# A change to a kernel

A Trainium2 kernel in raw Bass. Each change is traced through the code before it is run; then its result is given, and at the end why.

## The inputs

From the reference program:

~~~python
kernel_name = 'mk_seq_preln_d1_jaxref_r4_f01435'
_drawn_inputs = setup_inputs
def setup_inputs(seed: int=0):
    np.random.seed(seed)
    _w = jnp.asarray
    def _L0_attn_setup():
        import jax, jax.numpy as jnp
        import numpy as np
        BLOCK_H = 32
        BLOCK_W = 32
        N_FEAT = 1024
        K_FEAT = 1024
        key = jax.random.key(seed)
        k1, k2, k3 = jax.random.split(key, 3)
        data = jax.random.normal(k1, (4, 256, K_FEAT), dtype=jnp.float32)
        weight = jax.random.normal(k2, (N_FEAT, K_FEAT), dtype=jnp.float32) * 0.02
        nb, kb = (N_FEAT // BLOCK_H, K_FEAT // BLOCK_W)
        block_pattern = jax.random.randint(k3, (nb, kb), 0, 2, dtype=jnp.int32)
        mask = jnp.repeat(jnp.repeat(block_pattern, BLOCK_H, axis=0), BLOCK_W, axis=1)
        return {'data': data, 'weight': weight, 'mask': mask}
    _L0_attn_in = _L0_attn_setup()
    def _L0_ffn_setup():
        import jax, jax.numpy as jnp
        import numpy as np
        TOP_K = 2
        key = jax.random.key(seed)
        k0, k1, k2 = jax.random.split(key, 3)
        B, S, D, H, E = (4, 512, 1024, 1024, 8)
        sc = 1.0 / np.sqrt(D).astype(np.float32)
        x = jax.random.normal(k0, (B, S, D), dtype=jnp.float32)
        W_gate = jax.random.normal(k1, (D, E), dtype=jnp.float32) * sc
        b_gate = jnp.zeros((E,), dtype=jnp.float32)
        W_e = jax.random.normal(k2, (E, D, H), dtype=jnp.float32) * sc
        b_e = jnp.zeros((E, H), dtype=jnp.float32)
        return {'x': x, 'W_gate': W_gate, 'b_gate': b_gate, 'W_e': W_e, 'b_e': b_e}
    _L0_ffn_in = _L0_ffn_setup()
    _d = {'L0_attn_data': _L0_attn_in['data'], 'L0_attn_weight': _L0_attn_in['weight'], 'L0_attn_mask': _L0_attn_in['mask'], 'L0_ffn_W_gate': _L0_ffn_in['W_gate'], 'L0_ffn_b_gate': _L0_ffn_in['b_gate'], 'L0_ffn_W_e': _L0_ffn_in['W_e'], 'L0_ffn_b_e': _L0_ffn_in['b_e']}
    _x0 = _d['L0_attn_data']
    _d['L0_attn_data'] = jax.random.normal(jax.random.fold_in(jax.random.key(seed), 1), (4, 512, 1024), dtype=_x0.dtype)
    del _x0
    return _d
def setup_inputs(seed=0):
    import zlib
    import numpy as np
    out = dict(_drawn_inputs(seed))
    spreads = {'L0_ffn_b_gate': (0.0, 0.1), 'L0_ffn_b_e': (0.0, 0.1)}
    factors = {}
    for name, (base, spread) in spreads.items():
        noise = np.random.default_rng([zlib.crc32(name.encode()), seed]).standard_normal(out[name].shape)
        drawn = base * np.exp(spread * noise) if base else spread * noise
        out[name] = jnp.asarray(drawn.astype(out[name].dtype))
    for name, factor in factors.items():
        out[name] = (out[name] * factor).astype(out[name].dtype)
    return out
~~~

## The kernel

This version passes the check below. Parts that the changes do not touch are left out, as marked.

~~~python
from contextlib import ExitStack
import concourse.bass as bass
from concourse import mybir
F32 = mybir.dt.float32
F32R = mybir.dt.float32r
F16 = mybir.dt.float16
BF16 = mybir.dt.bfloat16
I32 = mybir.dt.int32
U16 = mybir.dt.uint16
ALU = mybir.AluOpType
ACT = mybir.ActivationFunctionType
AX = mybir.AxisListType
P = 128
# ... lines 14 to 17 left out
def build(nc, data, weight, w_gate, b_gate, w_e, b_e, data_t, weight_t, mask_blocks, out):
    N_TOK, D = data.shape
    N_EXP, _, H = w_e.shape
    KT = D // P
    NB = N_TOK // P
    HALF = 512
    NH = H // HALF
    NT = D // P
    SUB = 32
    NSUB = D // SUB
    JB = N_TOK // P
# ... lines 29 to 35 stand in the diff
    N_LATE = N_BLOCKS - EARLY
    LAST = N_BLOCKS - 1
    assert (SNAP + 1) * P * TOP_K >= EARLY * P * N_EXP and SNAP < NB - 3
    assert D == 1024 and H == D and weight.shape == (D, D) and NC == P and N_EXP == 8
    HD = D // 2
    N_QUART = 4
    QUARTER = D // N_QUART
    ctx = ExitStack()
    with ctx:
        x2_rows = nc.dram_tensor("x2_rows", (N_TOK, D), F32, kind="Internal").ap()
        x2_planes = nc.dram_tensor("x2_planes", (N_TOK, 2 * D), U16, kind="Internal").ap()
        cursor = [(nc.sbuf_base + 63) // 64 * 64]
        def at(name, shape, dt, offset):
            return nc.alloc_sbuf_tensor_at(name, shape, dt, offset=offset)
        def sb(name, shape, dt):
            size = 1
            for s in shape[1:]:
                size *= s
            size *= 2 if dt == F16 else 4
            t = at(name, shape, dt, cursor[0])
            cursor[0] += (size + 31) // 32 * 32
            return t
        slot_base = cursor[0]
        slots = sb("slots", [P, 2, 2, KT, H], F32R)
        slot_bytes = 2 * KT * H * 4
        w_stage = at("w_stage", [P, NT, D], F32, slot_base)
        mask_stage = at("mask_stage", [P, NT, D], I32, slot_base + NT * D * 4)
        row_stage = at("row_stage", [P, NT, D], F32, slot_base + NT * D * 4)
        w0_stage = at("w0_stage", [P, KT, H], F32, slot_base + slot_bytes // 2)
        wT = at("wT", [P, 2, KT, D], F32R, slot_base + slot_bytes)
        raw_offset = cursor[0]
        raw = sb("raw", [P, 2, H], F32)
        bias_offset = cursor[0]
        planes = [at("planes_even", [P, 2, D], U16, raw_offset), at("planes_odd", [P, 2, D], U16, bias_offset + H * 4)]
        bias_slot = sb("bias_slot", [P, 2, H], F32)
        xb = sb("xb", [P, 2, D], F32)
        xr_offset = cursor[0]
        xr = sb("xr", [P, 2, D], F32)
        xT = sb("xT", [P, 2, 2, KT, P], F32R)
        x2 = sb("x2", [P, 2, D], F32)
# ... lines 76 to 78 left out
        tri = sb("tri", [P, P], F16)
        ones16 = sb("ones16", [P, P], F16)
        lane = sb("lane", [P, P], F16)
        own = sb("own", [P, N_EXP], F32)
        first_col = sb("first_col", [P, 1], F32)
        tri_e = sb("tri_e", [P, N_EXP, N_EXP], F32)
        upto = sb("upto", [P, N_EXP], F32)
        eminus = sb("eminus", [P, 2], F32)
        spare = sb("spare", [P, 1], F32)
        half_neg = sb("half_neg", [P, 1], F32)
# ... lines 89 to 102 stand in the diff
        foldedT = sb("foldedT", [P, QUARTER], F32)
        blocks_k = sb("blocks_k", [P, KT, NSUB], BF16)
        blocks_n = sb("blocks_n", [P, KT, P // SUB], F16)
        share4 = sb("share4", [P, FIRST, N_EXP], F32)
        logit4 = sb("logit4", [P, FIRST, N_EXP], F32)
        rank4 = sb("rank4", [P, FIRST, N_EXP], F32)
        chosen4 = sb("chosen4", [P, FIRST, N_EXP], F16)
        chosen_tok4 = sb("chosen_tok4", [P, FIRST, N_EXP], F32)
        pos_i4 = sb("pos_i4", [P, FIRST, N_EXP], I32)
        pos_r4 = sb("pos_r4", [P, FIRST, N_EXP], I32)
        pos_j4 = sb("pos_j4", [P, FIRST, N_EXP], I32)
        assert cursor[0] <= rows_b_offset + D * 4
        cursor[0] = end
# ... lines 116 to 125 left out
        low_bits = sb("low_bits", [P, N_EXP], I32)
        high_bits = sb("high_bits", [P, N_EXP], I32)
        bg = sb("bg", [P, N_EXP], F32)
        st = sb("st", [P, 2, 6], F32)
        mv = sb("mv", [P, 2, 2], F32)
        rs = sb("rs", [P, 2], F32)
        share = sb("share", [P, N_EXP], F32)
        logit = sb("logit", [P, N_EXP], F32)
        gt = sb("gt", [P, N_EXP, N_EXP], F32)
        eq = sb("eq", [P, N_EXP, N_EXP], F32)
        rank = sb("rank", [P, N_EXP], F32)
        chosen = sb("chosen", [P, N_EXP], F16)
        chosen_tok = sb("chosen_tok", [P, 2, N_EXP], F32)
        count = sb("count", [P, N_EXP], F32)
# ... lines 140 to 146 stand in the diff
        rows_a_offset = cursor[0]
        rows_a = sb("rows_a", [P, D], F32)
        eq4 = at("eq4", [P, FIRST, N_EXP, N_EXP], F32, rows_a_offset)
        gt4 = at("gt4", [P, FIRST, N_EXP, N_EXP], F32, rows_a_offset + FIRST * N_EXP * N_EXP * 4)
        count_max = sb("count_max", [P, 1], F32)
        is_max = sb("is_max", [P, N_EXP], F32)
        best = sb("best", [P, 1], F32)
        first = sb("first", [P, N_EXP], F32)
        first_no = sb("first_no", [P, 1], F32)
        others = sb("others", [P, N_EXP], F32)
        expert_at = sb("expert_at", [P, N_EXP], I32)
# ... lines 158 to 160 left out
        order_row = sb("order_row", [P, N_EXP, JB], F16)
        order_col = sb("order_col", [P, 1], F32)
        ahead = sb("ahead", [P, P], F16)
# ... lines 164 to 168 left out
        tok_early = sb("tok_early", [P, EARLY], I32)
        end, cursor[0] = cursor[0], xr_offset
# ... lines 171 to 173 left out
        act_c16 = sb("act_c16", [P, 2], F16)
        queueT = sb("queueT", [P, P], F32)
        pick = sb("pick", [P, N_LATE], F32)
        meta_in = sb("meta_in", [P, N_LATE + N_EXP], F16)
        empty = sb("empty", [P, N_LATE], F32)
        tok_of = sb("tok_of", [P, N_LATE], I32)
        e_of = sb("e_of", [P, N_LATE], I32)
        slot_of = sb("slot_of", [P, N_LATE], I32)
        ready_of = sb("ready_of", [P, N_LATE], I32)
        through = sb("through", [P, N_EXP], I32)
        pace = sb("pace", [P, KT // 2, N_EXP - 1], I32)
# ... lines 185 to 194 stand in the diff
            if t < FIRST:
                return w_stage[:, 2 + t, cols]
            return (xr[:, 0, cols], x2T[:].rearrange("p k t -> p (k t)")[:, cols], xr[:, 1, cols])[t % 3]
        def uses_of(ring, t):
            return len([u for u in range(FIRST, t) if u % 3 == ring])
        def raw_t(t):
            place = {2: 0, 3: 1, 4: 6, 5: 7}.get(t)
            return xb[:, t % 2, :] if place is None else w_stage[:, place, :]
        spread = row_hot[:].rearrange("p e r -> p (e r)").rearrange("p (r q) -> p r q", q=P)
        sum_row = raw[:, 1, :]
# ... lines 205 to 232 left out
        def sem(name):
            return ctx.enter_context(nc.semaphore(name))
        def even_odd(name):
            return [sem(name + "_even"), sem(name + "_odd")]
        s_first, s_const, s_vconst = sem("s_first"), sem("s_const"), sem("s_vconst")
        s_wg, s_bg = sem("s_wg"), sem("s_bg")
        s_spare = sem("s_spare")
        s_w = [sem(f"s_w{r}") for r in range(NT)]
        s_m = [sem(f"s_m{r}") for r in range(NT)]
        l_x, l_raw, l_bias = (even_odd(n) for n in ("l_x", "l_raw", "l_bias"))
        l_x0 = [sem(f"l_x0_{t}") for t in range(FIRST + 2)]
        l_xr0 = [sem(f"l_xr0_{t}") for t in range(FIRST)]
        l_x1f = sem("l_x1f")
        s_r = [sem(f"s_r{r}") for r in range(NT)]
        l_xr, l_x1 = ([sem(f"{n}_{i}") for i in range(3)] for n in ("l_xr", "l_x1"))
        l_w0 = [sem(f"l_w0_{kt}") for kt in range(KT)]
        l_x2, l_add = (even_odd(n) for n in ("l_x2", "l_add"))
        l_gather = [sem(f"l_gather{i}") for i in range(3)]
        l_planes_in = even_odd("l_planes_in")
        c_sum, c_blocks, c_blocks_n, c_wlo = sem("c_sum"), sem("c_blocks"), sem("c_blocks_n"), sem("c_wlo")
        c_spread, c_spread_n, c_repeat = sem("c_spread"), sem("c_spread_n"), sem("c_repeat")
        c_masked, c_whi, c_rows = sem("c_masked"), sem("c_whi"), sem("c_rows")
        c_diag, c_sums, c_srow = sem("c_diag"), sem("c_sums"), sem("c_srow")
        c_cor, c_sown, c_shift = sem("c_cor"), sem("c_sown"), sem("c_shift")
        c_top4, c_place = sem("c_top4"), sem("c_place")
        c_mean1, c_sq1, c_t1, c_xhi, c_xlo = sem("c_mean1"), sem("c_sq1"), sem("c_t1"), sem("c_xhi"), sem("c_xlo")
        c_mm, c_res, c_st2, c_ln2 = sem("c_mm"), sem("c_res"), sem("c_st2"), sem("c_ln2")
        c_rs1, c_rs2 = sem("c_rs1"), sem("c_rs2")
        c_prep, c_part, c_fold, c_gw = sem("c_prep"), sem("c_part"), sem("c_fold"), sem("c_gw")
        c_fold_out, c_unfold = sem("c_fold_out"), sem("c_unfold")
        c_gate, c_gated, c_logit = sem("c_gate"), sem("c_gated"), sem("c_logit")
        c_top, c_pos, c_hot, c_ids, c_queue = sem("c_top"), sem("c_pos"), sem("c_hot"), sem("c_ids"), sem("c_queue")
        c_tab_d, c_tab_p = sem("c_tab_d"), sem("c_tab_p")
        c_hi0, c_lo0, c_split = sem("c_hi0"), sem("c_lo0"), sem("c_split")
        c_turn, c_rhi, c_rlo, c_half = sem("c_turn"), sem("c_rhi"), sem("c_rlo"), sem("c_half")
# ... lines 268 to 274 stand in the diff
        FIRST_KNOWN, FIRST_TOK = 4, 15
        HI0_AT = {10: (0,), 11: (1, 2), 12: (3,), 13: (4, 5), 14: (6,), 15: (7,)}
        GATHER_AT = NB - 2
        def by_dma(b):
            return b > EARLY + 2 and (b % 2 == 1 or b >= TAIL)
        def turns_of_pe(b):
            return len([c for c in range(1, b + 1) if not by_dma(c)])
# ... lines 282 to 291 stand in the diff
            return 3 if b % 2 == 1 else SPARE_RING
        def plane_rows_of(b):
            return len([c for c in range(1, b + 1) if by_dma(c) and c % 2 == b % 2])
# ... lines 295 to 302 stand in the diff
            return t - FIRST + 1
        def x_side(t):
            return psT[:, 0, :, :] if t == NB else raw_t(t).rearrange("p (k t) -> p k t", t=P)
        block = ctx.enter_context(nc.Block())
        NFIRST, NIDENT = 8, 5
        NCONST = 14
        NVCONST = 7
        WARM = (32, 24)
        PAIR = NT // NH
        @block.sync
        def _(eng):
            def load_x(t):
                if t in (2, 3, 4, 5):
                    eng.wait_ge(c_wlo, {2: 1, 3: 2, 4: 7, 5: 8}[t])
                elif t in (6, 7):
                    eng.wait_ge(c_xlo, t - 5)
                    eng.wait_ge(c_gate, t - 5)
                elif t >= 8:
                    eng.wait_ge(c_xlo, t - 1)
                    eng.wait_ge(c_gate, t - 1)
                landed = l_x0[t] if t < FIRST + 2 else l_x[t % 2]
                eng.dma_start(raw_t(t), data_t[t]).then_inc(landed, 16)
            def load_rows(t):
                if t < FIRST:
                    eng.wait_ge(c_wlo, 3 + t)
                elif t >= FIRST + 3:
                    eng.wait_ge(l_x1[t % 3], 16 * uses_of(t % 3, t))
                    eng.wait_ge(c_ln2, t - 2)
                landed = l_xr0[t] if t < FIRST else l_xr[t % 3]
                eng.dma_start(resid(t), data[t * P:(t + 1) * P, :]).then_inc(landed, 16)
# ... lines 333 to 348 left out
            def store_planes(t):
                eng.wait_ge(c_planes, t + 1)
# ... lines 351 to 386 left out
            def expert_of(place):
                return eng.value_load(expert_at[0:1, place:place + 1], min_val=0, max_val=N_EXP - 1)
# ... lines 389 to 410 left out
                eng.wait_ge(l_planes[p], 16 * (NB // 2))
            eng.wait_ge(c_sown, NH * (NB - FIRST))
            eng.wait_ge(c_sums, NH)
            eng.wait_ge(c_cor, NH * FIRST)
            for place in range(1, N_EXP):
                expert = expert_of(place)
                for kt in range(KT):
                    n = KT * (place - 1) + kt
                    if n >= 2:
                        eng.wait_ge(c_split, 2 * KT + 2 * (n - 1))
# ... lines 421 to 433 stand in the diff
                a, b = PASSES[i]
                for kt in range(KT):
                    last = eng.matmul(psum, xT[:, p, a, kt, :], moving(b, kt), start=(i == 0 and kt == 0 and not seeded),
                                      stop=(i == len(PASSES) - 1 and kt == KT - 1), skip_group_check=seeded)
                return last
            def products(psum, p, moving, seeded=False):
                for i in range(len(PASSES)):
                    last = one_pass(i, psum, p, moving, seeded)
                return last
            def w_half(n):
# ... lines 444 to 491 left out
            def enqueue(t):
# ... lines 493 to 495 left out
                for e in range(N_EXP):
                    last = eng.matmul(psQ[:, e * JB:(e + 1) * JB], row_hot[:, e, :], blk_tok[:, e, :],
                                      start=(t == 0 and e == 0), stop=(t == NB - 1), skip_group_check=True)
                last.then_inc(c_ids, 1)
# ... lines 500 to 511 left out
            def row_of_sums(n):
                eng.wait_ge(c_diag, PAIR * (n + 1))
                eng.wait_ge(c_res, NH + n + 1)
                eng.matmul(psT[:, 0, PAIR * n:PAIR * (n + 1), :].rearrange("p r n -> p (r n)"), ones[:],
                           diagonals[:, PAIR * n:PAIR * (n + 1), :].rearrange("p r n -> p (r n)"),
                           start=True, stop=True).then_inc(c_sums, 1)
            def gate(t):
# ... lines 519 to 522 left out
                for kt in range(KT):
                    q = kt % N_QUART
                    last = eng.matmul(psG[32 * q:32 * q + 32, 0:P], gates[:, kt, :], raw_t(t)[:, kt * P:(kt + 1) * P],
                                      start=(kt < N_QUART), stop=(kt >= KT - N_QUART))
                last.then_inc(c_gate, 1)
            def logits(t):
# ... lines 529 to 533 left out
                elif t > FIRST:
                    eng.wait_ge(c_top, TOP * (t - FIRST - 1) + 2)
                eng.matmul(psL4[:, t, :] if t < FIRST else psL, gated[:], fold, start=True, stop=True).then_inc(c_logit, 1)
# ... lines 537 to 635 left out
            last.then_inc(c_unfold, 1)
# ... lines 637 to 639 left out
            eng.matmul(psV, ones[:], fold_part[:], start=True, stop=True).then_inc(c_unfold, 1)
# ... lines 641 to 691 left out
            def transpose_rows(b):
                eng.wait_ge(l_gather[turns_of_pe(b) % 3], 16 * (turns_of_pe(b) // 3 + 1))
                if b == 0:
                    eng.wait_ge(c_sq1, NB)
                elif b == 1:
                    eng.wait_ge(c_xlo, NB + 1)
                elif b == 2:
                    eng.wait_ge(c_queue, 1)
                else:
                    eng.wait_ge(c_rhi, 2 * (b - 2))
                for kt in range(KT):
                    last = eng.transpose(psT[:, turn_bank(b), kt, :], rows_of(b, slice(kt * P, (kt + 1) * P)), ident[:])
                last.then_inc(c_t1 if b == 0 else c_turn, 1)
            eng.sem_inc(c_half, NH)
# ... lines 706 to 741 left out
            eng.wait_ge(c_rhi, 1)
# ... lines 743 to 754 left out
            for b in range(EARLY, N_BLOCKS):
                if b > EARLY and b + 1 < N_BLOCKS and not by_dma(b + 1):
                    transpose_rows(b + 1)
                s = eng.value_load(slot_of[0:1, b - EARLY:b - EARLY + 1], min_val=0, max_val=1)
                ready = eng.value_load(ready_of[0:1, b - EARLY:b - EARLY + 1], min_val=2 * KT, max_val=2 * KT * N_EXP)
                eng.wait_ge(c_rhi, 2 * b if by_dma(b) else 2 * b - 1)
                eng.wait_ge(c_split, ready)
                for n in range(NH):
                    cols = slice(n * HALF, (n + 1) * HALF)
# ... lines 764 to 773 left out
        def _(eng):
            def x_hi(t):
                if t == NB:
                    eng.wait_ge(c_t1, 1)
                elif t < FIRST + 2:
# ... lines 779 to 783 left out
                eng.activation(xT[:, t % 2, HI, :, :], x_side(t), ACT.Copy).then_inc(c_xhi, 1)
            def block_sums(c):
# ... lines 786 to 788 left out
                eng.activation(rows_a[:], mask_stage[:, c, :], ACT.Copy, accum_out=block_sum[:, c:c + 1]).then_inc(c_sum, 1)
# ... lines 790 to 792 left out
                eng.activation(blocks_k[:, c, :], diagonal[:], ACT.Copy, scale=block_sum[:, c:c + 1]).then_inc(c_blocks, 1)
            def w_hi(c):
                eng.wait_ge(c_masked, c + 1)
                eng.activation(wT[:, HI, c, :], w_stage[:, c, :], ACT.Copy).then_inc(c_whi, 1)
            def mean1(t):
# ... lines 798 to 807 left out
                eng.activation(junk(t), resid(t), ACT.Copy, scale=-1.0 / D, accum_out=minus_mean1[:, t:t + 1]).then_inc(c_mean1, 1)
# ... lines 809 to 817 left out
            def sum_diagonal(r):
                eng.wait_ge(c_rows, r + 1)
                eng.activation(diagonals[:, r, :], ident[:], ACT.Copy, scale=row_sum[:, r:r + 1]).then_inc(c_diag, 1)
            def copy_sums():
                eng.wait_ge(c_sums, NH)
                eng.activation(sum_row, psT[:, 0, :, :].rearrange("p k t -> p (k t)"), ACT.Copy).then_inc(c_srow, 1)
            def fold_out():
                eng.wait_ge(c_fold, 1)
                eng.activation(foldedT[:], psF, ACT.Copy).then_inc(c_fold_out, 1)
            def seed_mean(t, n):
# ... lines 828 to 831 left out
                eng.activation(psO[:, n, :], sum_row[:, n * HALF:(n + 1) * HALF], ACT.Copy,
                               scale=minus_mean1[:, t:t + 1]).then_inc(c_sown, 1)
            def gate_out(t):
                eng.wait_ge(c_gate, t + 1)
                if t > 0:
                    eng.wait_ge(c_logit, t)
                eng.activation(gated[:], psG[:, 0:P], ACT.Copy).then_inc(c_gated, 1)
            def split_planes(t):
# ... lines 840 to 842 left out
                elif t == 1:
                    eng.wait_ge(c_sums, NH)
                else:
                    eng.wait_ge(l_planes[t % 2], 16 * (t // 2))
                eng.activation(planes[t % 2][:], x2[:, t % 2, :].bitcast(U16).rearrange("p (d h) -> p h d", h=2), ACT.Copy).then_inc(c_planes, 1)
            def norm2(t):
                if t >= 2:
                    eng.wait_ge(l_x2[t % 2], 16 * (t // 2))
                    eng.wait_ge(c_planes, t - 1)
# ... lines 852 to 855 left out
            eng.activation(spread.rearrange("p r (g s) -> p (r g) s", s=SUB),
                           diagonal[:].unsqueeze(2).to_broadcast([P, NSUB, SUB]), ACT.Copy).then_inc(c_repeat, 1)
# ... lines 858 to 941 left out
            def seed_half(b, slot, n):
                cols = slice(n * HALF, (n + 1) * HALF)
# ... lines 944 to 951 left out
                eng.activation(psO[:, n, :], bias, ACT.Copy).then_inc(c_seed, 1)
            for i in range(LOOP, NB + 1):
# ... lines 954 to 966 left out
                if i < NB:
                    for kt in HI0_AT.get(i, ()):
                        eng.wait_ge(l_w0[kt], 16)
                        if kt == 0:
                            eng.wait_ge(l_x1f, 16 * FIRST)
                            eng.wait_ge(c_gate, FIRST + 2)
                            eng.wait_ge(c_xlo, FIRST + 2)
                            eng.wait_ge(c_ln2, FIRST)
                        eng.activation(slots[:, 0, HI, kt, :], w0_stage[:, kt, :], ACT.Copy).then_inc(c_hi0, 1)
                    gate_out(i)
                if i + 1 < NB:
                    stats1(i + 1)
                    seed_mean(i + 1, 0)
                if i < NB:
# ... lines 981 to 997 stand in the diff
            def rows_hi(b):
                eng.wait_ge(c_turn, turns_of_pe(b))
                if b >= 2:
                    eng.wait_ge(c_half, NH * b)
                else:
                    eng.wait_ge(c_mm, NH * NB)
                eng.activation(xT[:, b % 2, HI, :, :], psT[:, turn_bank(b), :, :], ACT.Copy).then_inc(c_rhi, 1)
                if b == 1:
                    eng.wait_ge(l_x1[1], 16 * uses_of(1, NB))
                else:
                    eng.wait_ge(c_rlo, b - 1)
                eng.activation(x2T[:], psT[:, turn_bank(b), :, :], ACT.Copy).then_inc(c_rhi, 1)
            def biases_of(b):
                if b < EARLY:
                    return None
                if b == EARLY:
                    eng.wait_ge(c_tab_d, 15)
                slot = eng.value_load(slot_of[0:1, b - EARLY:b - EARLY + 1], min_val=0, max_val=1)
# ... lines 1016 to 1022 stand in the diff
                    rows_hi(b + 1)
                if b + 1 < N_BLOCKS and by_dma(b + 1):
                    join_rows(b + 1)
                if b >= 2:
                    eng.wait_ge(l_add[b % 2], 16 * (b // 2))
                for n in range(NH):
                    eng.wait_ge(c_half, NH * (b + 1) + n + 1)
                    eng.activation(xb[:, b % 2, n * HALF:(n + 1) * HALF], psO[:, n, :], ACT.Relu,
                                   scale=1.0 / TOP_K).then_inc(c_out, 1)
                    if b + 1 < N_BLOCKS:
# ... lines 1033 to 1041 stand in the diff
        def _(eng):
            eng.wait_ge(s_first, NIDENT)
            eng.tensor_reduce(diagonal[:], ident[:].rearrange("p (q x) -> p x q", q=N_QUART), AX.X, ALU.add).then_inc(c_prep, 1)
            eng.memset(count[:], 0.0).then_inc(s_vconst, 1)
            eng.memset(two[:], float(TOP_K)).then_inc(s_vconst, 1)
            eng.memset(psF, 0.0).then_inc(s_vconst, 1)
            eng.memset(gates[:, :, 2 * N_EXP:], 0.0).then_inc(c_gw, 1)
            eng.wait_ge(s_const, NCONST - 1)
            eng.tensor_reduce(eminus[:, 0:1], upto[:], AX.X, ALU.add).then_inc(s_vconst, 1)
            eng.wait_ge(s_vconst, 4)
            eng.tensor_scalar(eminus[:, 1:2], eminus[:, 0:1], -1.0, 1.0, ALU.mult, ALU.add).then_inc(s_vconst, 1)
            eng.tensor_scalar(first_col[:], eminus[:, 0:1], float(P * JB), float(-P * JB * N_EXP), ALU.mult, ALU.add).then_inc(s_vconst, 1)
            eng.wait_ge(s_vconst, 6)
            eng.scalar_tensor_tensor(first_col[:], spare[:], float(P), first_col[:], ALU.mult, ALU.add).then_inc(s_vconst, 1)
            def stats2_half(t, n):
# ... lines 1057 to 1062 left out
                eng.bn_stats(st[:, n, :], resid(t, slice(n * HD, (n + 1) * HD))).then_inc(c_st2, 1)
# ... lines 1064 to 1072 left out
            def residual(t, n):
                cols = slice(n * HALF, (n + 1) * HALF)
# ... lines 1075 to 1079 left out
            def correct(t, n):
                cols = slice(n * HALF, (n + 1) * HALF)
# ... lines 1082 to 1087 left out
            def top2(t):
                g = group_of(t)
                base = TOP * (g - 1)
                eng.wait_ge(c_logit, t + 1)
# ... lines 1092 to 1120 left out
            def hots(t, pos_r, pos_j, toks):
                if t > 0:
                    eng.wait_ge(c_hot, HOT * t)
                    eng.wait_ge(c_ids, t)
                eng.tensor_tensor(blk_hot[:], lane[:, 0:JB].unsqueeze(1).to_broadcast([P, N_EXP, JB]),
                                  pos_j.unsqueeze(2).to_broadcast([P, N_EXP, JB]), ALU.is_equal).then_inc(c_hot, 1)
                eng.tensor_tensor(row_hot[:], lane[:].unsqueeze(1).to_broadcast([P, N_EXP, P]),
# ... lines 1128 to 1130 left out
            def take_places(t):
# ... lines 1132 to 1141 left out
                eng.tensor_tensor(pos_j[:], pos_i[:], high_bits[:], ALU.logical_shift_right).then_inc(c_place, 1)
# ... lines 1143 to 1148 left out
            def top2_first():
# ... lines 1150 to 1154 left out
                eng.wait_ge(c_logit, FIRST)
# ... lines 1156 to 1184 left out
            def places_first():
# ... lines 1186 to 1192 left out
                eng.tensor_tensor(pos_j4[:], pos_i4[:], high_bits[:].unsqueeze(1).to_broadcast(group4), ALU.logical_shift_right).then_inc(c_place, 1)
# ... lines 1194 to 1197 left out
            def read_queue():
                eng.wait_ge(c_ids, NB)
                eng.tensor_copy(queue[:], psQ).then_inc(c_queue, 1)
            def pick_first():
# ... lines 1202 to 1207 left out
                eng.scalar_tensor_tensor(first[:], lanes, float(-N_EXP), is_max[:], ALU.add, ALU.mult).then_inc(c_pick, 1)
# ... lines 1209 to 1211 left out
                eng.tensor_scalar(first_no[:], best[:], float(N_EXP), None, ALU.add).then_inc(c_first, 1)
# ... lines 1213 to 1219 left out
                eng.tensor_scalar(moved[:], first[:], first_no[:, 0:1], float(-JB), ALU.mult, ALU.mult).then_inc(c_first, 1)
                eng.wait_ge(c_first, 5)
                eng.scalar_tensor_tensor(moved[:, 0:1], first_no[:], float(JB), moved[:, 0:1], ALU.mult, ALU.add).then_inc(c_first, 1)
# ... lines 1223 to 1233 left out
                eng.tensor_scalar(late[:], order_col[:], float(EARLY), None, ALU.is_ge).then_inc(c_first, 1)
                eng.tensor_scalar(upto_place[:], lanes, float(N_EXP - 1), place[:, 0:1], ALU.subtract, ALU.is_ge).then_inc(c_first, 1)
            def early_tokens():
                eng.wait_ge(c_ids, SNAP + 1)
# ... lines 1238 to 1242 left out
                eng.tensor_scalar(tok_early[:], first_tok[:], -1.0, float(N_TOK), ALU.mult, ALU.add).then_inc(c_first, 1)
# ... lines 1244 to 1263 left out
            def gate_columns():
                eng.wait_ge(s_wg, 16)
                eng.tensor_reduce(wg_part[:], wg[:].rearrange("p k e -> p e k"), AX.X, ALU.add).then_inc(c_part, 1)
                eng.tensor_copy(gates[:, :, 0:N_EXP], wg[:]).then_inc(c_gw, 1)
            def fold_parts():
                eng.wait_ge(c_unfold, 1)
                folded = psU.rearrange("p (c q x) -> p q c x", q=N_QUART, x=32)[:, :, :, 0:N_EXP]
                eng.tensor_copy(gates[:, :, N_EXP:2 * N_EXP].rearrange("p (q c) e -> p q c e", q=N_QUART), folded).then_inc(c_gw, 1)
                eng.wait_ge(c_gw, 3)
                eng.tensor_reduce(fold_part[:], gates[:, :, N_EXP:2 * N_EXP].rearrange("p k e -> p e k"), AX.X, ALU.add).then_inc(c_part, 1)
            def fold_centre():
                eng.wait_ge(c_unfold, 2)
                eng.tensor_copy(wg_sum[:], psW).then_inc(c_gw, 1)
                eng.wait_ge(c_part, 2)
                eng.scalar_tensor_tensor(gates[:, :, N_EXP:2 * N_EXP], psV.unsqueeze(1).to_broadcast([P, KT, N_EXP]), -1.0 / D,
                                         gates[:, :, N_EXP:2 * N_EXP], ALU.mult, ALU.add).then_inc(c_gw, 1)
# ... lines 1280 to 1427 left out
            eng.scalar_tensor_tensor(tok_of[:], empty[:], float(N_TOK), psG[:, 64:64 + N_LATE], ALU.add, ALU.subtract).then_inc(c_tab_d, 1)
            eng.wait_ge(c_tab_p, 4)
            eng.tensor_scalar(e_of[:], psM[:, 0:N_LATE], float(N_EXP - 1), None, ALU.add).then_inc(c_tab_d, 1)
            eng.tensor_scalar(through[:], psM[:, N_LATE:], float(NH), float(NH * (1 + EARLY)), ALU.mult, ALU.add).then_inc(c_tab_d, 1)
            eng.wait_ge(c_tab_d, 12)
            eng.tensor_scalar(slot_of[:], e_of[:], 1, None, ALU.bitwise_and).then_inc(c_tab_d, 1)
            eng.tensor_scalar(ready_of[:], e_of[:], 1.0, float(2 * KT), ALU.add, ALU.mult).then_inc(c_tab_d, 1)
            for n in range(NH):
                eng.tensor_scalar(tok_half[:, n:n + 1], tok_col(LAST), float(NH), float(n), ALU.mult, ALU.add).then_inc(c_tok_half, 1)
            eng.wait_ge(c_mm, NH * NB)
            for kt in range(KT):
                if kt == KT - 1:
                    eng.wait_ge(l_bias[1], 16)
                split_chunk(1, kt)
            eng.wait_ge(c_tab_d, 15)
            for j in range(KT // 2):
                eng.scalar_tensor_tensor(pace[:, j, :], through[:, 0:N_EXP - 1], float(j), through[:, 1:N_EXP],
                                         ALU.add, ALU.min).then_inc(c_pace, 1)
            eng.wait_ge(c_pace, KT // 2)
            for j in range(KT // 2):
                eng.scalar_tensor_tensor(turn_no[:, j, :], through[:, 1:N_EXP], -2.0, pace[:, j, :],
# ... lines 1449 to 1464 stand in the diff
                        when = pace[0:1, kt // 2, e - 2:e - 1]
                        used = eng.value_load(when, min_val=NH, max_val=NH * (N_BLOCKS + 1))
                        eng.wait_ge(c_half, used)
                    if kt == KT - 1:
                        eng.wait_ge(l_bias[e % 2], 16 * (e // 2 + 1))
                    split_chunk(e, kt)
        @block.gpsimd
        def _(eng):
            eng.memset(ident[:], 0.0).then_inc(s_first, 1)
            eng.memset(group[:], 1.0).then_inc(s_first, 1)
# ... lines 1475 to 1509 left out
            def inverse_std1(t):
# ... lines 1511 to 1513 left out
                eng.tensor_scalar(rs[:, 0:1], squares1[:, t:t + 1], 1.0 / D, EPS, ALU.mult, ALU.add).then_inc(c_rs1, 1)
# ... lines 1515 to 1526 left out
                eng.tensor_scalar(drop, mean, -1.0, None, ALU.mult).then_inc(c_rs2, 1)
                eng.wait_ge(c_rs2, RS2 * t + 1)
                eng.tensor_tensor(inverse, rs[:, 1:2], half_neg[:], ALU.pow).then_inc(c_rs2, 1)
                eng.wait_ge(c_rs2, RS2 * t + 3)
                eng.tensor_scalar(shift, mean, inverse, -1.0, ALU.mult, ALU.mult).then_inc(c_rs2, 1)
            def gather_rows(b):
                if by_dma(b):
                    if turns_of_dma(b) == 1:
                        eng.wait_ge(c_clear, 1)
                        for p in range(2):
                            eng.wait_ge(l_planes[p], 16 * (NB // 2))
# ... lines 1538 to 1544 stand in the diff
                    return
                if b == 3:
                    eng.wait_ge(c_t1, 1)
                elif b > 3:
                    eng.wait_ge(c_turn, turns_of_pe(b) - 3)
                known = (SNAP + 1) * P if b < EARLY else N_TOK
                eng.indirect_dma_start(rows_of(b), None, x2_rows[0:known, :],
                                       bass.IndirectOffsetOnAxis(ap=tok_col(b), axis=0),
                                       bounds_check=known - 1, oob_is_err=False).then_inc(l_gather[turns_of_pe(b) % 3], 16)
            for t in range(FIRST):
                inverse_std1(t)
# ... lines 1556 to 1580 left out
            def rows_lo(b):
                eng.wait_ge(c_rhi, 2 * b)
                eng.tensor_tensor(xT[:, b % 2, LO, :, :], x2T[:], xT[:, b % 2, HI, :, :].bitcast(F32), ALU.subtract).then_inc(c_rlo, 1)
            def add_rows(b):
                if b > 0:
                    eng.wait_ge(l_add[(b - 1) % 2], 16 * ((b - 1) // 2 + 1))
                eng.wait_ge(c_out, NH * (b + 1))
                eng.indirect_dma_start(out, bass.IndirectOffsetOnAxis(ap=tok_col(b), axis=0),
                                       xb[:, b % 2, :], None, bounds_check=N_TOK - 1, oob_is_err=False,
                                       compute_op=ALU.add).then_inc(l_add[b % 2], 16)
            halves_out = out.rearrange("t (n h) -> (t n) h", n=NH)
            def add_last_rows():
                b = LAST
                eng.wait_ge(l_add[(b - 1) % 2], 16 * ((b - 1) // 2 + 1))
                eng.wait_ge(c_tok_half, NH)
                for n in range(NH):
                    eng.wait_ge(c_out, NH * b + n + 1)
                    eng.indirect_dma_start(halves_out, bass.IndirectOffsetOnAxis(ap=tok_half[:, n:n + 1], axis=0),
                                           xb[:, b % 2, n * HALF:(n + 1) * HALF], None, bounds_check=NH * N_TOK - 1, oob_is_err=False,
                                           compute_op=ALU.add).then_inc(l_add[b % 2], 16)
# ... lines 1601 to 1603 left out
                eng.wait_ge(l_x1[p], 16 * uses_of(p, NB))
            for p in range(2):
                eng.wait_ge(l_x2[p], 16 * (NB // 2))
            eng.wait_ge(s_spare, 16)
            eng.wait_ge(c_tab_d, 11)
            gather_rows(2)
            gather_rows(3)
            eng.wait_ge(c_planes, NB)
            eng.memset(x2[:, 1, :], 0.0).then_inc(c_clear, 1)
            add_rows(0)
# ... lines 1614 to 1633 stand in the diff
    import concourse.bacc as bacc
    from concourse.bass_utils import run_bass_kernel_spmd
    nc = bacc.Bacc("TRN2", target_bir_lowering=False, num_devices=1)
    B, S, D = inputs["L0_attn_data"].shape
    arrays, args = {}, []
    for name in _INS:
        a = np.ascontiguousarray(inputs[name])
        if name == "L0_attn_data":
            a = a.reshape(B * S, D)
        if name == "L0_ffn_W_gate":
            a = np.ascontiguousarray(a.reshape(D // P, P, -1).transpose(1, 0, 2)).reshape(P, -1)
        arrays[name] = a
        args.append(nc.dram_tensor(name, a.shape, mybir.dt.from_np(a.dtype), kind="ExternalInput").ap())
    blocks = arrays["L0_attn_data"].reshape(-1, P, D // P, P)
    arrays["data_t"] = np.ascontiguousarray(blocks.transpose(0, 3, 2, 1)).reshape(-1, P, D)
    arrays["weight_t"] = np.ascontiguousarray(arrays["L0_attn_weight"].T)
    squares = np.asarray(inputs["L0_attn_mask"]).reshape(D // 32, 32, D // 32, 32)
    arrays["mask_blocks"] = np.ascontiguousarray(squares.transpose(2, 0, 1, 3)).reshape(D, D)
    for name in ("data_t", "weight_t", "mask_blocks"):
        args.append(nc.dram_tensor(name, arrays[name].shape, mybir.dt.from_np(arrays[name].dtype), kind="ExternalInput").ap())
    args.append(nc.dram_tensor("rows_out", (B * S + P, D), F32, kind="ExternalOutput").ap())
    build(nc, *args)
    r = run_bass_kernel_spmd(nc, [arrays], core_ids=[0])
    return r.results[0]["rows_out"][:B * S].reshape(B, S, D)
~~~

## The check

Each version is built for the chip and then run in the instruction-level simulator with its race detector on. The run must end, and the outputs must be finite and agree with the reference within bounds. A version can fail by a data race, a semaphore race, a deadlock, NaN or inf, wrong values, a read of memory that it has not written, or a refusal by the build. The simulator fills memory that was never written with NaN and refuses most reads of bytes that still belong to an earlier tile. The race detector takes semaphore waits and drains, with what follows from them, as order. Queue order serves between TensorE's matmuls and transposes, except in the row-tile case below; on another engine it does not order a compute instruction's write after an earlier compute instruction's read, whatever the distance. It also counts as data races, when nothing orders them, two engines on one PSUM bank and 32-partition quadrant, reads included; two matmuls from different row tiles of one tiling mode into one bank and quadrant; and two Pool instructions in which different Q7 cores both read or both write the same 16 partitions, the cores being counted from each operand's start partition. A wait on an engine's compute instruction covers its earlier compute instructions. Most reads of SBUF or PSUM bytes last written under another tensor's name are refused, padding included.

## Change 1, to the kernel above

~~~diff
--- before.py
+++ after.py
@@ -29,7 +29,7 @@
     NC = N_EXP * JB
     N_BLOCKS = (TOP_K * N_TOK + N_EXP * (P - 1)) // P
     EARLY = 2
-    TAIL = 24
+    TAIL = 6
     SNAP = 7
     FIRST = 4
     LOOP = 8
@@ -89,14 +89,17 @@
         wg = sb("wg", [P, KT, N_EXP], F32)
         wg_part = sb("wg_part", [P, N_EXP], F32)
         wg_sum = sb("wg_sum", [P, N_EXP], F32)
-        gates = sb("gates", [P, KT, 32], F32)
         diagonal = sb("diagonal", [P, NSUB], F32)
         fold = diagonal[:, 0:2 * N_EXP]
         off_group = sb("off_group", [P, P // SUB], F32)
         block_sum = sb("block_sum", [P, KT], F32)
         row_sum = sb("row_sum", [P, NT], F32)
+        routing_offset = cursor[0]
+        row_hot = sb("row_hot", [P, N_EXP, P], F16)
+        gates = sb("gates", [P, KT, 32], F32)
         gated = sb("gated", [P, P], F32)
         ones = sb("ones", [P, P], F32)
+        assert cursor[0] == routing_offset + D * 4
         rows_b_offset = cursor[0]
         rows_b = sb("rows_b", [P, D], F32)
         end, cursor[0] = cursor[0], rows_b_offset
@@ -140,7 +143,6 @@
         pos_i = sb("pos_i", [P, N_EXP], I32)
         pos_r = sb("pos_r", [P, N_EXP], I32)
         pos_j = sb("pos_j", [P, N_EXP], I32)
-        row_hot = sb("row_hot", [P, N_EXP, P], F16)
         blk_hot = sb("blk_hot", [P, N_EXP, JB], F16)
         blk_tok = sb("blk_tok", [P, N_EXP, JB], F16)
         queue = sb("queue", [P, NC], F32)
@@ -185,10 +187,11 @@
         turn_part = sb("turn_part", [P, KT // 2, N_EXP - 1], I32)
         turn_no = sb("turn_no", [P, KT // 2, N_EXP - 1], I32)
         tail_no = sb("tail_no", [P, KT // 2, N_EXP - 1], I32)
-        after_turn = sb("after_turn", [P, KT // 2, N_EXP - 1], I32)
+        tail_part = sb("tail_part", [P, KT // 2, N_EXP - 1], I32)
+        after_turn = [sb(f"after_turn_{p}", [P, KT // 2, N_EXP - 1], I32) for p in ("even", "odd")]
         tok_half = sb("tok_half", [P, NH], I32)
         assert cursor[0] <= xr_offset + D * 4 and end <= nc.sbuf_usable_end
-        turned = at("turned", [P, 2 * KT, P], U16, xr_offset + D * 4)
+        turned = [at("turned_even", [P, 2 * KT, P], U16, routing_offset), at("turned_odd", [P, 2 * KT, P], U16, xr_offset + D * 4)]
         def rows_of(b, cols=slice(0, D)):
             return (rows_a[:, cols], rows_b[:, cols], x2[:, 0, cols], x2[:, 1, cols])[ring_of(b)]
         def resid(t, cols=slice(0, D)):
@@ -268,7 +271,8 @@
         c_out, c_seed, c_bits = sem("c_out"), sem("c_seed"), sem("c_bits")
         c_first, c_pick = sem("c_first"), sem("c_pick")
         c_pace = sem("c_pace")
-        c_planes, c_clear, l_turn = sem("c_planes"), sem("c_clear"), sem("l_turn")
+        c_planes, c_clear = sem("c_planes"), sem("c_clear")
+        l_turn = even_odd("l_turn")
         l_planes = even_odd("l_planes")
         c_tok_half = sem("c_tok_half")
         ST, TOP, PLACE, HOT, RS1, RS2, GATES = 3, 11, 4, 3, 2, 4, 5
@@ -282,10 +286,16 @@
         def turns_of_dma(b):
             return len([c for c in range(1, b + 1) if by_dma(c)])
         def gather_lead(b):
-            return 4 if by_dma(b) and not by_dma(b - 1) else 3
-        def turn_lead(b):
-            return 2 if by_dma(b - 1) else 3
-        SPARE_RING = turns_of_pe(TAIL - 6) % 3
+            return 4 if by_dma(b) else 3
+        SPARE_TURN = turns_of_pe(TAIL - 2) - 2
+        SPARE_RING = SPARE_TURN % 3
+        def turned_by(b):
+            return turned[turns_of_dma(b) % 2][:]
+        def landed(b):
+            k = turns_of_dma(b)
+            return l_turn[k % 2], 16 * (1 + (k + 1) // 2)
+        def block_turned(k):
+            return [b for b in range(N_BLOCKS) if by_dma(b)][k - 1]
         def ring_of(b):
             if not by_dma(b):
                 return turns_of_pe(b) % 3
@@ -295,8 +305,6 @@
         N_TURNS = turns_of_dma(TAIL - 1)
         assert TAIL % 2 == 0 and not by_dma(TAIL - 2)
         assert [b for b in range(TAIL) if by_dma(b)] == list(range(5, 5 + 2 * N_TURNS, 2))
-        def added_by_end(p):
-            return (N_BLOCKS - 1 - p) // 2 + 1 + (NH - 1 if p == LAST % 2 else 0)
         def turn_bank(b):
             return 0 if b == 0 else (b + 1) % 2
         def group_of(t):
@@ -421,13 +429,19 @@
                     if kt % 2 == 0 and n > KT:
                         pair = n // 2 - 1
                         if n == KT + 2:
-                            eng.wait_ge(c_pace, KT + 7)
-                        turned_by = after_turn[0:1, pair % (KT // 2), pair // (KT // 2) - 1:pair // (KT // 2)]
-                        eng.wait_ge(l_turn, eng.value_load(turned_by, min_val=16, max_val=16 * (turns_of_dma(LAST) + 1)))
+                            eng.wait_ge(c_pace, KT + 11)
+                        place_pair = (slice(0, 1), pair % (KT // 2), slice(pair // (KT // 2) - 1, pair // (KT // 2)))
+                        landed_by = [eng.value_load(after_turn[p][place_pair], min_val=16, max_val=16 * (turns_of_dma(LAST) + 1))
+                                     for p in range(2)]
+                        for p in range(2):
+                            eng.wait_ge(l_turn[p], landed_by[p])
                     eng.dma_start(raw[:, kt % 2, :], w_rows(expert, kt)).then_inc(l_raw[kt % 2], 16)
                 load_bias(place, expert)
             for p in range(2):
-                eng.wait_ge(l_add[p], 16 * added_by_end(p))
+                added = (N_BLOCKS - 1 - p) // 2 + 1
+                if p == LAST % 2:
+                    added += NH - 1
+                eng.wait_ge(l_add[p], 16 * added)
         @block.tensor
         def _(eng):
             def one_pass(i, psum, p, moving, seeded=False):
@@ -981,17 +995,24 @@
                     split_planes(i - 1)
             def turn_rows(b):
                 eng.wait_ge(l_planes_in[b % 2], 16 * plane_rows_of(b))
-                if turns_of_dma(b) == 1:
+                k = turns_of_dma(b)
+                if k == 1:
                     eng.wait_ge(l_x1[2], 16 * uses_of(2, NB))
                     eng.wait_ge(c_ln2, NB)
+                elif k == 2:
+                    eng.wait_ge(c_ids, NB)
+                    eng.wait_ge(c_gate, NB)
+                    eng.wait_ge(c_logit, NB)
+                    eng.wait_ge(c_sums, NH)
+                    eng.wait_ge(c_unfold, 2)
                 else:
-                    eng.wait_ge(c_rhi, 2 * (b + 1 - turn_lead(b)))
-                eng.dma_start_transpose(turned[:], rows_of(b).bitcast(U16)).then_inc(l_turn, 16)
+                    eng.wait_ge(c_rhi, 2 * block_turned(k - 2))
+                eng.dma_start_transpose(turned_by(b), rows_of(b).bitcast(U16)).then_inc(l_turn[k % 2], 16)
             def join_rows(b):
-                eng.wait_ge(l_turn, 16 * (turns_of_dma(b) + 1))
+                eng.wait_ge(*landed(b))
                 eng.wait_ge(c_rlo, b - 1)
                 eng.activation(x2T[:].bitcast(U16).rearrange("p k (t h) -> p h (k t)", h=2),
-                               turned[:].rearrange("p (h k) t -> p h (k t)", h=2), ACT.Copy).then_inc(c_rhi, 1)
+                               turned_by(b).rearrange("p (h k) t -> p h (k t)", h=2), ACT.Copy).then_inc(c_rhi, 1)
                 eng.wait_ge(c_rhi, 2 * b - 1)
                 eng.wait_ge(c_half, NH * b)
                 eng.activation(xT[:, b % 2, HI, :, :], x2T[:], ACT.Copy).then_inc(c_rhi, 1)
@@ -1016,7 +1037,8 @@
                 ready = eng.value_load(ready_of[0:1, b - EARLY:b - EARLY + 1], min_val=2 * KT, max_val=2 * KT * N_EXP)
                 eng.wait_ge(c_split, ready)
                 return slot
-            eng.sem_inc(l_turn, 16)
+            for p in range(2):
+                eng.sem_inc(l_turn[p], 16)
             rows_hi(1)
             for b in range(N_BLOCKS):
                 if 1 < b + 1 < N_BLOCKS and b != 1 and not by_dma(b + 1):
@@ -1033,9 +1055,8 @@
                         if n == 0:
                             slot = biases_of(b + 1)
                         seed_half(b + 1, slot, n)
-                    for c in (b + 2, b + 3):
-                        if n == 0 and c < N_BLOCKS and by_dma(c) and c - b == turn_lead(c):
-                            turn_rows(c)
+                    if n == 0 and b + 3 < N_BLOCKS and by_dma(b + 3):
+                        turn_rows(b + 3)
                     if b == 1 and n == 0:
                         rows_hi(b + 1)
         @block.vector
@@ -1449,16 +1470,22 @@
                                          ALU.add, ALU.min).then_inc(c_pace, 1)
             eng.wait_ge(c_pace, KT)
             eng.tensor_scalar(turn_part[:], turn_no[:], -3.0, None, ALU.add).then_inc(c_pace, 1)
-            eng.tensor_scalar(after_turn[:], turn_no[:], float(3 - 2 * TAIL), 0.0, ALU.add, ALU.max).then_inc(c_pace, 1)
+            eng.tensor_scalar(tail_part[:], turn_no[:], float(5 - 2 * TAIL), 0.0, ALU.add, ALU.max).then_inc(c_pace, 1)
             eng.wait_ge(c_pace, KT + 2)
             eng.tensor_scalar(turn_no[:], turn_part[:], 2, None, ALU.logical_shift_right).then_inc(c_pace, 1)
-            eng.tensor_scalar(tail_no[:], after_turn[:], 1, None, ALU.logical_shift_right).then_inc(c_pace, 1)
+            eng.tensor_scalar(tail_no[:], tail_part[:], 1, None, ALU.logical_shift_right).then_inc(c_pace, 1)
             eng.wait_ge(c_pace, KT + 4)
             eng.scalar_tensor_tensor(turn_part[:], turn_no[:], float(N_TURNS), tail_no[:], ALU.min, ALU.add).then_inc(c_pace, 1)
             eng.wait_ge(c_pace, KT + 5)
             eng.tensor_scalar(turn_no[:], turn_part[:], float(turns_of_dma(LAST)), 1.0, ALU.min, ALU.add).then_inc(c_pace, 1)
             eng.wait_ge(c_pace, KT + 6)
-            eng.tensor_scalar(after_turn[:], turn_no[:], 16.0, None, ALU.mult).then_inc(c_pace, 1)
+            eng.tensor_scalar(turn_part[:], turn_no[:], 1.0, None, ALU.add).then_inc(c_pace, 1)
+            eng.tensor_scalar(tail_no[:], turn_no[:], 1, None, ALU.logical_shift_right).then_inc(c_pace, 1)
+            eng.wait_ge(c_pace, KT + 8)
+            eng.tensor_scalar(tail_part[:], turn_part[:], 1, None, ALU.logical_shift_right).then_inc(c_pace, 1)
+            eng.tensor_scalar(after_turn[1][:], tail_no[:], 1.0, 16.0, ALU.add, ALU.mult).then_inc(c_pace, 1)
+            eng.wait_ge(c_pace, KT + 9)
+            eng.tensor_scalar(after_turn[0][:], tail_part[:], 16.0, None, ALU.mult).then_inc(c_pace, 1)
             for e in range(2, N_EXP):
                 for kt in range(KT):
                     if kt % 2 == 0:
@@ -1538,7 +1565,7 @@
                     elif b == TAIL:
                         eng.wait_ge(c_clear, 2)
                     else:
-                        eng.wait_ge(l_turn, 16 * (turns_of_dma(b - 2) + 1))
+                        eng.wait_ge(*landed(b - 2))
                     eng.indirect_dma_start(rows_of(b).bitcast(U16), None, x2_planes,
                                            bass.IndirectOffsetOnAxis(ap=tok_col(b), axis=0),
                                            bounds_check=N_TOK - 1, oob_is_err=False).then_inc(l_planes_in[b % 2], 16)
@@ -1614,20 +1641,18 @@
             for b in range(1, N_BLOCKS):
                 if b + 1 < N_BLOCKS and not by_dma(b + 1):
                     rows_lo(b + 1)
+                if b == TAIL - 5:
+                    eng.wait_ge(c_turn, SPARE_TURN)
+                    eng.memset(rows_of(TAIL), 0.0).then_inc(c_clear, 1)
                 for c in (b + 3, b + 4):
                     if c < N_BLOCKS and c - b == gather_lead(c):
                         gather_rows(c)
-                if b == TAIL - 4:
-                    eng.wait_ge(c_turn, turns_of_pe(TAIL - 6))
-                    eng.memset(rows_of(TAIL), 0.0).then_inc(c_clear, 1)
                 if b + 1 < N_BLOCKS and by_dma(b + 1):
                     rows_lo(b + 1)
                 if b < LAST:
                     add_rows(b)
                 else:
                     add_last_rows()
-            for p in range(2):
-                eng.wait_ge(l_add[p], 16 * added_by_end(p))
 _INS = ["L0_attn_data", "L0_attn_weight", "L0_ffn_W_gate", "L0_ffn_b_gate", "L0_ffn_W_e", "L0_ffn_b_e"]
 def kernel(**inputs):
     import numpy as np
~~~

### Trace

1. The hunks in order.
 - TAIL goes from 24 to 6.
 - `row_hot`, `gates`, `gated`, `ones` become contiguous from `routing_offset`, with an assert of D*4 bytes; `row_hot` leaves its old place.
 - In the `xr` alias area: new `tail_part`, two `after_turn` tiles and the odd one of two `turned` tiles (at `xr_offset + D*4`); the even one is at `routing_offset`.
 - `l_turn` becomes an even/odd pair.
 - New helpers `SPARE_TURN`, `turned_by`, `landed`, `block_turned`; `gather_lead` is changed; `added_by_end` is inlined on sync.
 - Sync waits on both `l_turn` semaphores with loaded values.
 - Scalar: `turn_rows`, `join_rows`, and a turn lead of 3 everywhere.
 - Vector: extra pace arithmetic.
 - GpSimd: `landed(b - 2)`, the clear moved to b == TAIL-5, final `l_add` waits removed.

2. Constants. N_TOK=2048, NB=16, N_BLOCKS=(4096+1016)//128=39, LAST=38. `by_dma` now holds for 5..38, so `turns_of_dma(b)`=b-4, 34 in all, and k has the parity of b. N_TURNS=`turns_of_dma(5)`=1; the assert compares [5] with range(5,7,2), and `by_dma(4)` is false. SPARE_TURN=`turns_of_pe(4)`-2=2, SPARE_RING=2. Both asserts hold.

3. Space. 2048+1024+512+512=4096=D*4, so the assert holds; all sizes are multiples of 32, so `turned_even` keeps the 32-byte alignment that DMA transpose needs. The printed tiles of the `xr` area sum to 2560 bytes of 4096 (growth 256); lines 171 to 173 are left out, leaving 1536 for them. The permanent area only moves `row_hot` and `gates`, so it does not grow.

4. Rows rings. Blocks 0..4 take rings 0,1,2,0,1; odd DMA blocks take `x2[:,1]`, even ones `x2[:,0]`. Is `x2[:,0]` free when cleared? Block 2 was its last user; the clear waits `c_turn` ≥ 2, which is block 2's PE transpose (block 0 increments `c_t1`). That transpose waited for its gather. `gather_rows(6)` runs at Pool b=2 behind `wait_ge(c_clear, 2)`. Block 5 waits `c_clear` ≥ 1 at b=1, now after the second memset was issued; both increments come from the one Pool queue in order, so value 1 is always the first memset. Closed.

5. Pool order. b=1: `rows_lo(2)`, clear, `gather_rows(4)` (waits `c_turn` 1, block 1's transpose, freeing `rows_b`), `gather_rows(5)`, `add_rows(1)`. b=2: `rows_lo(3)`, gather 6. b=3: `rows_lo(4)`, gather 7. From b=4: gather b+4, then `rows_lo(b+1)`. The last gather is 38 at b=34. Every block 4..38 is gathered once.

6. `landed`: k=1 gives `l_turn[1]` ≥ 32; k=2 gives `l_turn[0]` ≥ 32; k=3 gives 48; k=34 gives 16*(1+17)=288. Each semaphore starts at 16 by `eng.sem_inc`, so the counts match. Can k and k+2 be in flight together and mix increments? `turn_rows(b+2)` waits `l_planes_in` of gather b+2, which waited `landed(b)`. They are serial per parity; the same chain serialises gathers on `l_planes_in`. Closed.

7. Neighbouring turns k and k+1 may now be in flight at once. The Trainium skill's DMA page warns of corruption between two transposing streams, and counts all transposes issued from ACT as one stream. Only scalar issues them here. Closed.

8. `turned` reuse. At scalar b the turn is for b+3, k=b-1; for k≥3 it waits `c_rhi` ≥ 2*`block_turned(k-2)`=2*(b+1). Trip b=4: block 7, k=3, value 10, which is the second activation of `join_rows(5)`, issued earlier in that same trip. The read of `turned_odd` is therefore complete. Last trip b=35: block 38, k=34, waits 72, block 36. Closed.

9. First use of `turned_even`, block 6 at scalar b=3. Earlier accesses include these: `row_hot` was written by vector (and by scalar as `spread`) and read by `enqueue` (`c_ids` 16); `gates` read by `gate` (`c_gate` 16), by vector's `fold_part` before `c_unfold` 2 and by its `fold_centre` before `gate`; `gated` written by `gate_out` and read by `logits` (`c_logit` 16); `ones` read for `c_sums` and `c_unfold`. Could a left-out PE matmul, for the tables say, read `ones` later? Before the turn, scalar passes `wait_ge(c_half, NH * (b + 1) + n + 1)` at 9: block 3's first half. PE completes matmuls in order, so everything PE issued before block 3 is covered. Vector's table work is before `c_tab_d` 15, already waited at block EARLY. No printed access on another engine touches the region later. Left-out Pool lines cannot be checked, but the four tiles have no visible late Pool use.

10. Pipeline deadlock? Scalar b: `join_rows(b+1)` needs turn b+1 (scalar b-2) and `c_rlo` ≥ b, from Pool b-1, whose gather b+3 waits `landed(b+1)`, also scalar b-2. Pool b-1 follows `add_rows(b-2)`, which needs `c_out` from scalar b-2. `turn_rows(b+3)` needs gather b+3 from the same Pool trip. For b=3: gather 6 at Pool b=2 follows `rows_lo(3)`, fed by `rows_hi(3)` at scalar b=2. PE's `transpose_rows(4)` waits `c_rhi` 4, available at scalar b=1. Nothing points forward.

11. `join_rows` back to back: x2T rewriting waits `c_rlo` ≥ b-1, and that `rows_lo` itself waited `c_rhi` 2(b-1), covering scalar's own read. `xT[:, b % 2]` waits `c_half` ≥ 2b, block b-2 finished. Closed.

12. Pace semaphore. `c_pace` is 8 after the loops; turn_part 9, tail_part 10, turn_no 11, tail_no 12, turn_part 13, turn_no 14, turn_part 15, tail_no 16, tail_part 17, odd 18, even 19. The waits KT+2, +4, +5, +6, +8, +9 come before each read of a fresh result and each overwrite; KT+9=17 covers `tail_part`. Sync waits KT+11=19, all of them.

13. Pace values. With h the `c_half` target, k=min((h-3)>>2,1)+(max(h-7,0)>>1): h=6 gives 0, 7 gives 1, 9 gives 2, matching turn k issued after `c_half` ≥ 2k+5 (scalar b=k+1). M=min(k,34)+1; odd 16*((M>>1)+1), even 16*((M+1)>>1). k=1: 32 and 16; k=2: 32 and 32; k=34: 288 and 288. All equal step 6 and lie within min 16, max 560.

14. Can sync wait for a turn that needs a weight not yet loaded? Scalar seeds block b+1 before the turn, with `c_split` for its expert. h ≤ through-2; if B is the last block up to the previous place, through=2B+4, so 2b+3 ≤ 2B+2 gives b ≤ B-1 and b+1 ≤ B. That expert is loaded before the one sync now loads. Closed.

15. Ending. Sync still waits 16*21 and 16*19 on `l_add`; even blocks 20 plus one extra half, odd 19. The removed Pool waits repeat these.

16. Weighing. No fault is found. The riskiest new access is the first transpose into `turned_even` over the routing tiles; `wait_ge(c_ids, NB)` with its four companions, and the preceding `c_half` wait, close it. What remains open is only the size of lines 171 to 173 and unseen Pool lines. The forecast is a pass.

Verdict before the run: it passes the check (chance of passing: 87 in 100).

### Result

The version passed the check. It also gave the right result on a Trainium2 chip.

## Why change 1 passed

A near version failed with a semaphore race:

~~~text
SemaphoreRace: Activation (I-13039) increments semaphore 230:l_turn from 32 to 48 and is not ordered after Pool (I-16513)'s wait for it >= 32, which can be met by Activation (I-12987) (incremented it to 32) and also by this update: on hardware the wait may pass after either.
~~~

From that version to this one (the hunks that bear on the fault; 5 others are left out):

~~~diff
--- before.py
+++ after.py
@@ -271,5 +272,6 @@
         c_first, c_pick = sem("c_first"), sem("c_pick")
         c_pace = sem("c_pace")
-        c_planes, c_clear, l_turn = sem("c_planes"), sem("c_clear"), sem("l_turn")
+        c_planes, c_clear = sem("c_planes"), sem("c_clear")
+        l_turn = even_odd("l_turn")
         l_planes = even_odd("l_planes")
         c_tok_half = sem("c_tok_half")
@@ -290,4 +292,7 @@
         def turned_by(b):
             return turned[turns_of_dma(b) % 2][:]
+        def landed(b):
+            k = turns_of_dma(b)
+            return l_turn[k % 2], 16 * (1 + (k + 1) // 2)
         def block_turned(k):
             return [b for b in range(N_BLOCKS) if by_dma(b)][k - 1]
@@ -1000,7 +1008,7 @@
                 else:
                     eng.wait_ge(c_rhi, 2 * block_turned(k - 2))
-                eng.dma_start_transpose(turned_by(b), rows_of(b).bitcast(U16)).then_inc(l_turn, 16)
+                eng.dma_start_transpose(turned_by(b), rows_of(b).bitcast(U16)).then_inc(l_turn[k % 2], 16)
             def join_rows(b):
-                eng.wait_ge(l_turn, 16 * (turns_of_dma(b) + 1))
+                eng.wait_ge(*landed(b))
                 eng.wait_ge(c_rlo, b - 1)
                 eng.activation(x2T[:].bitcast(U16).rearrange("p k (t h) -> p h (k t)", h=2),
@@ -1551,5 +1566,5 @@
                         eng.wait_ge(c_clear, 2)
                     else:
-                        eng.wait_ge(l_turn, 16 * (turns_of_dma(b - 2) + 1))
+                        eng.wait_ge(*landed(b - 2))
                     eng.indirect_dma_start(rows_of(b).bitcast(U16), None, x2_planes,
                                            bass.IndirectOffsetOnAxis(ap=tok_col(b), axis=0),
~~~

The easiest break is the completion count of transposes that now overlap. Change 1 puts neighbouring turns k and k+1 in separate buffers: from k = 3 on `turn_rows` waits for the join two turns back, `2 * block_turned(k - 2)`, and the waits of its `k == 2` branch do not name turn 1, so turn 2 need not follow turn 1's landing.

The near version kept one `l_turn`. Its Pool wait for >= 32 is likely the one in `gather_rows(7)`, 16 * (turns_of_dma(5) + 1), meant for block 5's turn. I-12987 (to 32) is likely turn 1 and I-13039 (32 to 48) turn 2. Nothing orders turn 2 after that wait, which is what the message rejects, nor after turn 1's increment, which the wait counted.

Here `.then_inc(l_turn[k % 2], 16)` and `landed` separate the parities, so turn 2 counts on the other semaphore. Turn 3 cannot start early: it waits on `l_planes_in` of gather 7, which followed `wait_ge(*landed(b - 2))` for turn 1. Each semaphore thus has one transpose in flight.

The original shared `l_turn` safely because a consecutive turn waited on `c_rhi` of the preceding block's join. The rule comes from the message; the Trainium skill's DMA page agrees: one semaphore per in-flight slot. Harm to the near version on a chip is likely, not run.

The trace in hindsight. The forecast was right. Step 6 decided it: "They are serial per parity" gives each of the two semaphores here the order between its increments that the near version's single semaphore lacked, and its values 32, 32, 48 and 288 recount correctly. Step 16 ranks the first write into `turned_even` as riskiest; the near version's failure lay instead in the count closed by step 6. The `c_pace` total of 19, the 2560 bytes and the `l_add` totals 21 and 19 hold on recount. The `turn_no` formula under steps 13 and 14 ends in the diff, `ALU.add, ALU.min`, which gives step 14 its bound h ≤ through-2. Step 3 left lines 171 to 173 open and step 9 unseen Pool lines; the pass settles these for the check, and the correct chip result agrees. Step 7's single-stream reading is consistent with the chip run.

To carry over. When a change lets two DMAs that shared one completion semaphore be in flight together, check that each semaphore's next increment is ordered after the waits for the previous count, or after the increments that those waits counted; with alternating semaphores, such waits for the previous count need a wait chain from DMA k to DMA k+2.
